# A change to a kernel

A Trainium2 kernel in raw Bass. Each change is traced through the code before it is run; then its result is given, and at the end why.

## The inputs

The reference program's inputs, by name, type and shape:

~~~text
L0_attn_x: float32 [8, 256, 128]
L0_attn_Wq: float32 [128, 128]
L0_attn_bq: float32 [128]
L0_attn_Wkd: float32 [128, 64]
L0_attn_bkd: float32 [64]
L0_attn_Wku: float32 [32, 256]
L0_attn_bku: float32 [256]
L0_attn_Wo: float32 [128, 128]
L0_attn_bo: float32 [128]
L0_ffn_shared_w1: float32 [512, 128]
L0_ffn_shared_b1: float32 [512]
L0_ffn_shared_w2: float32 [128, 512]
L0_ffn_shared_b2: float32 [128]
L0_ffn_router_w: float32 [8, 128]
L0_ffn_router_b: float32 [8]
L0_ffn_spec_w1: float32 [8, 512, 128]
L0_ffn_spec_b1: float32 [8, 512]
L0_ffn_spec_w2: float32 [8, 128, 512]
L0_ffn_spec_b2: float32 [8, 128]
L0_c: float32 [8, 128]
L0_wmod: float32 [128, 768]
L1_attn_alpha: float32 [1, 1, 128]
L1_attn_fc_w: float32 [128, 128]
L1_attn_fc_b: float32 [128]
L1_attn_fc_r_w: float32 [128, 128]
L1_attn_fc_r_b: float32 [128]
L1_attn_fc_i_w: float32 [128, 128]
L1_attn_fc_i_b: float32 [128]
L1_attn_fc_gate_w: float32 [128, 128]
L1_attn_fc_gate_b: float32 [128]
L1_attn_norm_w: float32 [128]
L1_attn_norm2_w: float32 [128]
L1_attn_mlp_gate_w: float32 [384, 128]
L1_attn_mlp_gate_b: float32 [384]
L1_attn_mlp_fc_w: float32 [384, 128]
L1_attn_mlp_fc_b: float32 [384]
L1_attn_out_w: float32 [128, 384]
L1_attn_out_b: float32 [128]
L1_ffn_Wg: float32 [128, 8]
L1_ffn_W1: float32 [8, 128, 256]
L1_ffn_W3: float32 [8, 128, 256]
L1_ffn_W2: float32 [8, 256, 128]
L1_c: float32 [8, 128]
L1_wmod: float32 [128, 768]
~~~

## The kernel

This version passes the check below. Parts that the changes do not touch are left out, as marked.

~~~python
import concourse.bass as bass
from concourse import mybir
from contextlib import ExitStack
TOK, D, BATCHES, SEQ = 2048, 128, 8, 256
BLK, NBLK = 512, 4
HEADS, HD, GROUPS = 16, 8, 4
UNITS = BATCHES * GROUPS
E0, F0 = 9, 512
E1, F1 = 8, 256
SCALE = HD ** -0.5
MASKED = -1e30
VECS = dict(bo=1, bq=4, q_sign=1, q_keep=1, k_keep=1, b1=4 * E0, pb=4, gb=3, fb=3,
            outb=1, alpha=1, norm=1, norm2=1, bkd=1, c=16, prio=8)
MATS = dict(wkd=64, wq=512, wo=512, router=8, wg=8, l1=4 * 128 + 3 * 384)
def columns(widths):
    at, out = 0, {}
    for name, width in widths.items():
        out[name] = at
        at += width
    return out, at
VAT, VN = columns(VECS)
MAT_AT, MN = columns(MATS)
def build(nc, xT, wmod, vecs, mats, kmats, rows, b2, w0, w1, comb0, comb1, outT):
    f32, r32, bf16 = mybir.dt.float32, mybir.dt.float32r, mybir.dt.bfloat16
    ALU, ACT, AX = mybir.AluOpType, mybir.ActivationFunctionType, mybir.AxisListType
    ctx = ExitStack()
    with ctx:
        def sb(name, shape, dt=f32):
            return ctx.enter_context(nc.sbuf_tensor(name, shape, dt))
        def sem(name):
            return ctx.enter_context(nc.semaphore(name))
        def f(ap):
            return ap.bitcast(f32)
        def blk(tile, t, n=BLK):
            return tile[:, t * n:(t + 1) * n]
        X = sb("X", [128, TOK])
        HN = sb("HN", [128, TOK])
        HH = sb("HH", [128, TOK], r32)
        HL = sb("HL", [128, TOK], r32)
        XC = sb("XC", [128, TOK])
        STAT = sb("STAT", [128, TOK])
        AR = sb("AR", [128, 17408])
        RA = sb("RA", [128, 8192], r32)
        WS = sb("WS", [128, 1024])
        WH = sb("WH", [128, 2, 1024], r32)
        WL = sb("WL", [128, 2, 1024], r32)
        V = sb("V", [128, VN])
        M = sb("M", [128, MN])
        LH = sb("LH", [128, MATS["l1"]], r32)
        LL = sb("LL", [128, MATS["l1"]], r32)
        KM = sb("KM", [65, 640])
        ROWS = sb("ROWS", [128, 136])
        B2 = sb("B2", [E0, 128])
        MOD = sb("MOD", [128, 2, 6, 8])
        MC = sb("MC", [128, 2, 2, 8])
        GS = sb("GS", [128, 2, 2, 8])
        GA = sb("GA", [128, 2, 2, 8])
        MG = sb("MG", [128, 2, 2, 8])
        BI = sb("BI", [128, 2, 4])
        SC = sb("SC", [128, 16])
        CON = sb("CON", [128, 4])
        OND = sb("OND", [128, 128])
        IDF = sb("IDF", [128, 128])
        IDB = sb("IDB", [128, 128], bf16)
        MQ = sb("MQ", [128, 256])
        MKK = sb("MKK", [128, 128], bf16)
        SP = sb("SP", [128, 4])
        PS = ctx.enter_context(nc.psum_tensor("PS", [128, 8, 512], f32))
        def vec(name, i=0):
            return V[:, VAT[name] + i:VAT[name] + i + 1]
        def mat(name, i=0, n=128):
            return M[:, MAT_AT[name] + i * n:MAT_AT[name] + (i + 1) * n]
        WMOD = AR[:, 0:1536]
        ON = AR[:, 0:8192].rearrange("p (g n) -> p g n", g=4)
        LAT = AR[0:65, 8192:10240]
        VALL = AR[:, 10240:12288].rearrange("p (i c) -> p i c", i=16)
        PR = AR[:, 12288:15360].rearrange("p (r j n) -> p r j n", r=2, j=4)
        VX = AR[:, 15360:17408].rearrange("p (b k n) -> p b k n", b=2, k=2)
        QKX = RA[:, 0:2048].rearrange("p (g k n) -> p g k n", g=4, k=2)
        QX, KX = QKX[:, :, 0, :], QKX[:, :, 1, :]
        QM = RA[:, 2048:2560].rearrange("p (r n) -> p r n", r=2)
        QKR = RA[:, 2560:3072].rearrange("p (k n) -> p k n", k=2)
        MASKED_S = STAT[:, 0:1024].rearrange("p (q j n) -> p q j n", q=2, j=2)
        QKT = sb("QKT", [128, 2, 256])
        KEPT = sb("KEPT", [128, 4])
        SIGNED = sb("SIGNED", [128, 4])
        NM = sb("NM", [128, 8])
        MP = sb("MP", [128, 2, 128], r32)
        OT = sb("OT", [128, 2, 256])
        SU = sb("SU", [128, 2, 256])
        G = AR[:, 0:2048].rearrange("p (c n) -> p c n", c=4)
        SG = AR[:, 2048:3072].rearrange("p (c n) -> p c n", c=2)
        YW = AR[:, 3072:4096].rearrange("p (r n) -> p r n", r=2)
        ACC = AR[:, 4096:6144]
        WB = AR[:, 6144:10240].rearrange("p (r n) -> p r n", r=2)
        CT = AR[:, 10240:12288]
        GH = RA[:, 0:4096].rearrange("p (r c n) -> p r c n", r=2, c=4)
        GL = RA[:, 4096:8192].rearrange("p (r c n) -> p r c n", r=2, c=4)
        R_, I_, GATE, HS, A_, SA = (AR[:, 2048 * i:2048 * (i + 1)] for i in range(6))
        H2 = AR[:, 12288:14336]
        GG = AR[:, 14336:15872].rearrange("p (c n) -> p c n", c=3)
        PF = AR[:, 15872:17408].rearrange("p (c n) -> p c n", c=3)
        RT = {n: AR[:, 12288 + 128 * i:12416 + 128 * i].rearrange("p (i e) -> p i e", e=8)
              for i, n in enumerate(("lg", "e", "k1", "k2", "e2", "w"))}
        RM = {n: sb("RM_" + n, [128, 16]) for n in ("m", "m1", "km1", "m2", "km2", "den")}
        COMB = sb("COMB", [128, 16, E0])
        in_x = [sem(f"in_x{t}") for t in range(NBLK)]
        in_vec, in_mod, in_mats, in_k, in_rows = map(sem, ("in_vec", "in_mod", "in_mats", "in_k", "in_rows"))
        const_done, ident_done, silu_done, mod_psum, mod_done, gate_done, sp_done = map(
            sem, ("const_done", "ident_done", "silu_done", "mod_psum", "mod_done", "gate_done", "sp_done"))
        mean_done, cen_done, sq_done, var_done, lnv_done, rstd_done, nrm_done, hn_done, hh_done, hl_done = map(
            sem, ("mean_done", "cen_done", "sq_done", "var_done", "lnv_done", "rstd_done", "nrm_done",
                  "hn_done", "hh_done", "hl_done"))
        x_upd, y_scaled = sem("x_upd"), sem("y_scaled")
        out_done = sem("out_done")
        kd_done, lat_done, v_psum, vall_done, ones_done = map(
            sem, ("kd_done", "lat_done", "v_psum", "vall_done", "ones_done"))
        (proj_done, qk_evac, qx_ready, s_done, max_done, mp_ready, mt_done, qm_ready, st_done,
         exp_done, pv_done, ot_done, su_done, ls_done, rsx_done, on_done, vx_ready, wo_done) = map(
            sem, ("proj_done", "qk_evac", "qx_ready", "s_done", "max_done", "mp_ready",
                  "mt_done", "qm_ready", "st_done", "exp_done", "pv_done", "ot_done", "su_done",
                  "ls_done", "rsx_done", "on_done", "vx_ready", "wo_done"))
        l1_split = sem("l1_split")
        x_part = sem("x_part")
        qk_bias = sem("qk_bias")
        bias_done = sem("bias_done")
        flipped = sem("flipped")
        latent_one = sem("latent_one")
        p1_psum, p1_done, a_done, sa_done, hsi_done, sqrt_done, s_ready, scan_done, hs2_mul, hs2_done = map(
            sem, ("p1_psum", "p1_done", "a_done", "sa_done", "hsi_done", "sqrt_done", "s_ready", "scan_done",
                  "hs2_mul", "hs2_done"))
        ln_done = sem("ln_done")
        mlp_psum, gg_done, pf_done, ph_done, pl_done, z_psum, z_done = map(
            sem, ("mlp_psum", "gg_done", "pf_done", "ph_done", "pl_done", "z_psum", "z_done"))
        def moe_sems(n):
            names = ("logits", "lg", "exps", "rstep", "comb", "combT", "ct", "stored", "b2_psum", "acc_init",
                     "gate_psum", "first_gates", "w_in", "split", "wb_in0", "wb_in1", "h", "act", "prod", "gh", "lo", "y", "ymul", "acc")
            return {k: sem(f"moe{n}_{k}") for k in names}
        moe = [moe_sems(0), moe_sems(1)]
        block = ctx.enter_context(nc.Block())
        def values_of(b0, kt, a, b):
            return VX[:, b0 % 2, kt, :].rearrange("p (h c) -> p h c", c=32)[:, :, a:b]
        def centred(k):
            return {0: 0, 1: 1, 2: 2, 5: 3}[k]
        turns = [(2, 0), (2, 1), (3, 0), (2, 2), (3, 1), (2, 3), (3, 2), (3, 3)]
        def norm_at(k, t):
            return 8 + turns.index((k, t)) if k in (2, 3) else 4 * k + t
        projected = [(p, t) for t in range(NBLK) for p in (0, 1, 3)] + [(2, t) for t in range(NBLK)]
        def evacuated(i):
            return sum(p != 3 for p, _ in projected[:i + 1])
        def mean_bank(k, t):
            return 4 + t if k == 2 else t
        def variance_bank(k, t):
            if k in (2, 3):
                return 4 + t
            return 6 + t % 2 if k == 4 else 4 + norm_at(k, t) % 2
        def split_at(k):
            return {1: 0, 3: 1, 4: 2, 5: 3}[k]
        @block.sync
        def _(sp):
            sp.dma_start(V[:, :], vecs).then_inc(in_vec, 16)
            for t in range(NBLK):
                sp.dma_start(blk(X, t), blk(xT, t)).then_inc(in_x[t], 16)
            sp.dma_start(WMOD, wmod).then_inc(in_mod, 16)
            sp.dma_start(KM[:, :], kmats).then_inc(in_k, 16)
            sp.dma_start(M[:, :], mats).then_inc(in_mats, 16)
            sp.dma_start(ROWS[:, :], rows).then_inc(in_rows, 16)
            sp.dma_start(B2[:, :], b2).then_inc(in_rows, 16)
            for n, (w, comb, ne, width) in enumerate(((w0, comb0, E0, 1024), (w1, comb1, E1, 768))):
                s = moe[n]
                for e in range(2):
                    if e == 1:
                        sp.wait_ge(s["split"], 2)
                    elif n == 1:
                        sp.wait_ge(moe[0]["split"], 2 * E0)
                    sp.dma_start(WS[:, 0:width], w[e, :, :]).then_inc(s["w_in"], 16)
                sp.wait_ge(s["ct"], 4)
                sp.dma_start(comb, CT[0:ne, :]).then_inc(s["stored"], 16)
                sp.wait_ge(s["stored"], 16)
                for e in range(n, 2):
                    sp.dma_start(WB[:, e, :], comb[e:e + 1, :].to_broadcast([128, TOK])).then_inc(s[f"wb_in{e}"], 16)
                def later(e, slot):
                    sp.wait_ge(s["split"], 2 * e)
                    sp.dma_start(WS[:, 0:width], w[bass.ds(e, 1), :, :].rearrange("a p n -> p (a n)")).then_inc(s["w_in"], 16)
                    sp.wait_ge(s["ymul"], (4 if n == 0 else 8) * (e - 1))
                    sp.dma_start(WB[:, slot, :], comb[bass.ds(e, 1), :].to_broadcast([128, TOK])).then_inc(s[f"wb_in{slot}"], 16)
                with sp.Fori(0, 3) as it:
                    for u in range(2):
                        later(2 * it + 2 + u, u)
                if ne == 9:
                    later(8, 0)
            for t in range(NBLK):
                sp.wait_ge(x_upd, 4 * 3 + t + 1)
                sp.dma_start(blk(outT, t), blk(X, t)).then_inc(out_done, 16)
            sp.wait_ge(out_done, 16 * NBLK)
        @block.gpsimd
        def _(gp):
            gp.memset(CON[:, 0:1], 1e-5).then_inc(const_done, 1)
            gp.memset(CON[:, 1:2], 1e-6).then_inc(const_done, 1)
            gp.memset(CON[:, 2:3], 1.0).then_inc(const_done, 1)
            gp.memset(OND[:, :], 1.0 / D).then_inc(const_done, 1)
            for m in (IDF, IDB, MQ, MKK, MP):
                gp.memset(f(m[:]) if m is MP else m[:], 0.0).then_inc(ident_done, 1)
            gp.wait_ge(ident_done, 5)
            for m in (IDF, IDB):
                gp.affine_select(out=m[:, :], in_=m[:, :], compare_op=ALU.not_equal, fill=1.0, base=0,
                                 pattern=[[-1, 128]], channel_multiplier=1).then_inc(ident_done, 1)
            gp.affine_select(out=MQ[:, 128:256], in_=MQ[:, 128:256], compare_op=ALU.is_ge, fill=MASKED, base=0,
                             pattern=[[-1, 128]], channel_multiplier=1).then_inc(ident_done, 1)
            gp.affine_select(out=MKK[:, :], in_=MKK[:, :], compare_op=ALU.is_ge, fill=MASKED, base=0,
                             pattern=[[1, 128]], channel_multiplier=-1).then_inc(ident_done, 1)
            for b0 in range(2):
                gp.memset(VX[:, b0, :, :], 0.0).then_inc(ones_done, 1)
            gp.wait_ge(ones_done, 2)
            for b0 in range(2):
                for kt in range(2):
                    gp.memset(values_of(b0, kt, 16, 24), 1.0).then_inc(ones_done, 1)
            gp.wait_ge(in_k, 16)
            km = KM[:, 0:512].rearrange("p (h r c) -> p h r c", r=4, c=8)
            gp.tensor_scalar(km[:, :, 0:2, :], km[:, :, 0:2, :], -1.0, 0.0, ALU.mult, ALU.add).then_inc(flipped, 1)
            gp.tensor_scalar(km[:, :, 3, :], km[:, :, 3, :], -1.0, 0.0, ALU.mult, ALU.add).then_inc(flipped, 1)
            gp.wait_ge(in_mats, 16)
            qm = M[:, MAT_AT["wq"]:MAT_AT["wq"] + 512].rearrange("p (h r c) -> p h r c", r=4, c=8)
            gp.tensor_scalar(qm[:, :, 0, :], qm[:, :, 0, :], -1.0, 0.0, ALU.mult, ALU.add).then_inc(flipped, 1)
            gp.tensor_scalar(qm[:, :, 2:4, :], qm[:, :, 2:4, :], -1.0, 0.0, ALU.mult, ALU.add).then_inc(flipped, 1)
            lm = M[:, MAT_AT["l1"]:MAT_AT["l1"] + MATS["l1"]]
            gp.tensor_scalar(LH[:, :], lm, 1.0, 0.0, ALU.mult, ALU.add).then_inc(l1_split, 1)
            gp.wait_ge(l1_split, 1)
            gp.tensor_tensor(out=LL[:, :], in0=lm, in1=f(LH[:, :]), op=ALU.subtract).then_inc(l1_split, 1)
            def split_weights(n, e, slot, width):
                s = moe[n]
                gp.tensor_scalar(WH[:, slot, 0:width], WS[:, 0:width], 1.0, 0.0, ALU.mult, ALU.add)\
                  .then_inc(s["split"], 1)
                gp.wait_ge(s["split"], 2 * e + 1)
                gp.tensor_tensor(out=WL[:, slot, 0:width], in0=WS[:, 0:width], in1=f(WH[:, slot, 0:width]),
                                 op=ALU.subtract).then_inc(s["split"], 1)
            def split_hidden(k, src, t):
                if k in (3, 4):
                    gp.wait_ge(nrm_done, norm_at(k, t) + 1)
                else:
                    gp.wait_ge(hn_done, 8 * centred(k) + 2 * t + 2)
                gp.tensor_scalar(blk(HH, t), blk(src, t), 1.0, 0.0, ALU.mult, ALU.add).then_inc(hh_done, 1)
            def experts(n, ne, width):
                s = moe[n]
                def acc(m, t, e=None):
                    gp.wait_ge(s["ymul"], m + 1)
                    if e is not None:
                        gp.wait_ge(s["w_in"], 16 * (e + 1))
                        gp.wait_ge(s["y"], m + 3)
                    if not isinstance(m, int) or m > 0:
                        gp.wait_ge(s["acc"], m)
                    gp.tensor_tensor(out=blk(ACC, t), in0=blk(ACC, t), in1=YW[:, t % 2, :], op=ALU.add)\
                      .then_inc(s["acc"], 1)
                gp.wait_ge(s["acc_init"], 4)
                for m in range(8):
                    acc(m, m % 4, 2 + m // 4 if m % 4 == 1 else None)
                    if m % 4 == 1:
                        split_weights(n, 2 + m // 4, m // 4, width)
                with gp.Fori(1, 3) as it:
                    for u in range(8):
                        acc(8 * it + u, u % 4, 2 * it + 2 + u // 4 if u % 4 == 1 else None)
                        if u % 4 == 1:
                            split_weights(n, 2 * it + 2 + u // 4, u // 4, width)
                for m in range(24, 32):
                    acc(m, m % 4, 8 if m == 25 and ne == 9 else None)
                    if m == 25 and ne == 9:
                        split_weights(n, 8, 0, width)
            def join(n):
                gp.wait_ge(qk_evac, 4 * n + 4)
                if n >= 4:
                    gp.wait_ge(st_done, 2 * n - 6)
                gp.tensor_tensor(out=QKX[:, n % 4, :, :], in0=QKT[:, :, :], in1=f(QKR), op=ALU.subtract)\
                  .then_inc(qx_ready, 2)
            for n in range(3):
                join(n)
            for n in range(UNITS):
                if n + 3 < UNITS:
                    join(n + 3)
            gp.wait_ge(moe[0]["w_in"], 16)
            split_weights(0, 0, 0, 1024)
            for t in range(NBLK):
                split_hidden(1, HN, t)
            for c in range(4):
                gp.wait_ge(moe[0]["act"], 2 * (c + 1))
                gp.tensor_tensor(out=GL[:, 0, c, :], in0=G[:, c, :], in1=f(GH[:, 0, c, :]), op=ALU.subtract)\
                  .then_inc(moe[0]["lo"], 1)
            gp.wait_ge(moe[0]["w_in"], 32)
            split_weights(0, 1, 1, 1024)
            experts(0, E0, 1024)
            gp.wait_ge(moe[0]["y"], 4 * E0)
            for e in range(2):
                gp.wait_ge(moe[1]["w_in"], 16 * (e + 1))
                split_weights(1, e, e, 768)
            for t in range(NBLK):
                split_hidden(3, XC, t)
            for t in range(NBLK):
                split_hidden(4, XC, t)
            for t in range(NBLK):
                for c in range(3):
                    i = 3 * t + c
                    gp.wait_ge(pf_done, i + 1)
                    if t >= 2:
                        gp.wait_ge(z_psum, t - 1)
                    gp.tensor_scalar(GH[:, t % 2, c, :], PF[:, c, :], 1.0, 0.0, ALU.mult, ALU.add)\
                      .then_inc(ph_done, 1)
            for t in range(NBLK):
                split_hidden(5, HN, t)
        @block.scalar
        def _(act):
            def square(k, src, t):
                if k in (0, 1, 2, 5):
                    act.wait_ge(cen_done, 4 * centred(k) + t + 1)
                elif k == 3:
                    act.wait_ge(hn_done, 16 + 2 * t + 2)
                else:
                    act.wait_ge(hs2_done, t + 1)
                if k > 0:
                    act.wait_ge(nrm_done, norm_at(k - 1, t) + 1)
                act.activation(blk(STAT, t), blk(src, t), ACT.Square).then_inc(sq_done, 1)
            def inverse(k, t):
                eps = CON[:, 1:2] if k in (3, 4) else CON[:, 0:1]
                at = norm_at(k, t)
                act.wait_ge(var_done, at + 1)
                act.activation(blk(STAT, t), PS[:, variance_bank(k, t), :], ACT.Ln, bias=eps).then_inc(lnv_done, 1)
                act.wait_ge(lnv_done, at + 1)
                act.activation(blk(STAT, t), blk(STAT, t), ACT.Exp, scale=-0.5).then_inc(rstd_done, 1)
            def norm_stats(k, src):
                act.preload_act_table_set("natural_log_exp_and_others")
                for t in range(NBLK):
                    square(k, src, t)
                    if t > 0:
                        inverse(k, t - 1)
                inverse(k, NBLK - 1)
            def router_exp(n):
                s = moe[n]
                act.wait_ge(s["lg"], 3)
                act.activation(RT["e"][:, :, :], RT["lg"][:, :, :], ACT.Exp).then_inc(s["exps"], 1)
            act.wait_ge(in_vec, 16)
            act.activation(SC[:, :], V[:, VAT["c"]:VAT["c"] + 16], ACT.Silu).then_inc(silu_done, 1)
            norm_stats(0, XC)
            act.activation(SP[:, 0:1], vec("alpha"), ACT.Abs).then_inc(sp_done, 1)
            act.wait_ge(sp_done, 1)
            act.activation(SP[:, 1:2], SP[:, 0:1], ACT.Exp, scale=-1.0).then_inc(sp_done, 1)
            act.wait_ge(sp_done, 2)
            act.wait_ge(const_done, 4)
            act.activation(SP[:, 2:3], SP[:, 1:2], ACT.Ln, bias=CON[:, 2:3]).then_inc(sp_done, 1)
            for t in range(NBLK):
                act.wait_ge(kd_done, t + 1)
                act.activation(LAT[0:64, t * BLK:(t + 1) * BLK], PS[0:64, t, :], ACT.Gelu, bias=vec("bkd")[0:64, :])\
                   .then_inc(lat_done, 1)
            def evac_proj(n, g):
                if isinstance(n, int) and n == 0:
                    act.wait_ge(qk_bias, 2)
                act.wait_ge(proj_done, n + 1)
                if not (isinstance(n, int) and n == 0):
                    act.wait_ge(qx_ready, 2 * n)
                act.activation(QKT[:, 0, :], PS[:, 6, 0:256], ACT.Identity,
                               bias=KEPT[:, g:g + 1], scale=vec("q_keep")).then_inc(qk_evac, 1)
                act.activation(QKR[:, 0, :], PS[:, 6, 0:256], ACT.Identity,
                               bias=SIGNED[:, g:g + 1]).then_inc(qk_evac, 1)
                act.activation(QKT[:, 1, :], PS[:, 6, 256:512], ACT.Copy, scale=vec("k_keep")).then_inc(qk_evac, 1)
                act.activation(QKR[:, 1, :], PS[:, 6, 256:512], ACT.Copy).then_inc(qk_evac, 1)
            def exps(n, n0):
                for h in range(2):
                    act.wait_ge(st_done, 2 * n + h + 1)
                    if n0 >= 2:
                        act.wait_ge(pv_done, n - 1)
                    act.activation(PR[:, n0 % 2, 2 * h:2 * h + 2, :], PS[:, 2 + 2 * h:4 + 2 * h, 0:384],
                                   ACT.Exp, scale=SCALE).then_inc(exp_done, 1)
            def evac_out(n, n0):
                act.wait_ge(pv_done, n + 1)
                if n0 >= 2:
                    act.wait_ge(on_done, n - 1)
                act.activation(OT[:, n0 % 2, :], PS[:, 7, 0:256], ACT.Copy).then_inc(ot_done, 1)
            def recip(n, n0):
                act.wait_ge(su_done, n + 1)
                act.activation(SU[:, n0 % 2, :], SU[:, n0 % 2, :], ACT.Ln).then_inc(ls_done, 1)
                act.wait_ge(ls_done, n + 1)
                act.activation(SU[:, n0 % 2, :], SU[:, n0 % 2, :], ACT.Exp, scale=-1.0).then_inc(rsx_done, 1)
            def step(n0, it=0):
                n = n0 + 8 * it
                if n0 >= 2:
                    evac_out(n - 2, n0 - 2)
                exps(n, n0)
                if n0 + 3 < UNITS:
                    evac_proj(n + 3, (n0 + 3) % 4)
                if n0 >= 2:
                    recip(n - 2, n0 - 2)
            act.preload_act_table_set("natural_log_exp_and_others")
            evac_proj(0, 0)
            evac_proj(1, 1)
            evac_proj(2, 2)
            for n in range(4):
                step(n)
            with act.Fori(0, 3) as it:
                for u in range(8):
                    step(4 + u, it)
            for n in range(28, UNITS):
                step(n)
            evac_out(30, 30)
            recip(30, 30)
            square(1, XC, 0)
            square(1, XC, 1)
            evac_out(31, 31)
            recip(31, 31)
            inverse(1, 0)
            square(1, XC, 2)
            inverse(1, 1)
            inverse(1, 2)
            square(1, XC, 3)
            inverse(1, 3)
            router_exp(0)
            s = moe[0]
            def gelus(m, m0, e):
                for c in range(4):
                    act.wait_ge(s["h"], 4 * m + c + 1)
                    if m0 >= 1:
                        act.wait_ge(s["lo"], 4 * m - 4 + c + 1)
                    if m0 >= 2:
                        act.wait_ge(s["y"], m - 1)
                    if m0 % 4 == 0 and c == 0:
                        act.wait_ge(bias_done, e + 1)
                    bias = BI[:, m0 // 4 % 2, c:c + 1]
                    act.activation(G[:, c, :], PS[:, c, :], ACT.Gelu_apprx_tanh, bias=bias).then_inc(s["act"], 1)
                    act.activation(GH[:, m0 % 2, c, :], PS[:, c, :], ACT.Gelu_apprx_tanh, bias=bias)\
                       .then_inc(s["act"], 1)
                    if m0 % 4 == 3 and c == 0 and m0 < 35:
                        act.activation(BI[:, (m0 // 4 + 1) % 2, :], V[:, bass.ds(VAT["b1"] + 4 * e + 4, 4)],
                                       ACT.Copy).then_inc(bias_done, 1)
            act.activation(BI[:, 0, :], V[:, VAT["b1"]:VAT["b1"] + 4], ACT.Copy).then_inc(bias_done, 1)
            for m in range(8):
                gelus(m, m, m // 4)
            with act.Fori(1, 4) as it:
                for u in range(8):
                    gelus(8 * it + u, 8 + u, 2 * it + u // 4)
            for m in range(32, 36):
                gelus(m, m, 8)
            square(2, XC, 0)
            act.preload_act_table_set("natural_log_exp_and_others")
            square(2, XC, 1)
            inverse(2, 0)
            inverse(2, 1)
            square(3, HN, 0)
            square(2, XC, 2)
            inverse(3, 0)
            square(3, HN, 1)
            inverse(2, 2)
            square(2, XC, 3)
            inverse(3, 1)
            inverse(2, 3)
            for t in (2, 3):
                square(3, HN, t)
                inverse(3, t)
            for i, (p, t) in enumerate(projected):
                if p == 3:
                    continue
                act.wait_ge(p1_psum, i + 1)
                func = (ACT.Sigmoid, ACT.Sigmoid, ACT.Gelu)[p]
                act.activation(blk((R_, I_, GATE)[p], t), PS[:, i % 8, :], func, bias=vec("pb", p))\
                   .then_inc(p1_done, 1)
            act.preload_act_table_set("natural_log_exp_and_others")
            act.wait_ge(sp_done, 5)
            for t in range(NBLK):
                act.wait_ge(p1_done, evacuated(projected.index((0, t))))
                act.activation(blk(A_, t), blk(R_, t), ACT.Exp, scale=SP[:, 3:4]).then_inc(a_done, 1)
            def root(t):
                act.wait_ge(sa_done, 2 * t + 2)
                act.activation(blk(SA, t), blk(SA, t), ACT.Ln).then_inc(ln_done, 1)
                act.wait_ge(ln_done, t + 1)
                act.activation(blk(SA, t), blk(SA, t), ACT.Exp, scale=0.5).then_inc(sqrt_done, 1)
            root(0)
            root(1)
            square(4, H2, 0)
            root(2)
            inverse(4, 0)
            square(4, H2, 1)
            root(3)
            inverse(4, 1)
            for t in (2, 3):
                square(4, H2, t)
                inverse(4, t)
            act.preload_act_table_set("gelu_and_others")
            for t in range(NBLK):
                for c in range(3):
                    i = 3 * t + c
                    act.wait_ge(mlp_psum, i + 1)
                    if t >= 1:
                        act.wait_ge(pf_done, i - 2)
                    act.activation(GG[:, c, :], PS[:, c, :], ACT.Gelu, bias=vec("gb", c)).then_inc(gg_done, 1)
            act.preload_act_table_set("natural_log_exp_and_others")
            square(5, XC, 0)
            square(5, XC, 1)
            inverse(5, 0)
            square(5, XC, 2)
            inverse(5, 1)
            square(5, XC, 3)
            inverse(5, 2)
            inverse(5, 3)
            router_exp(1)
            s1 = moe[1]
            def silu(m, c):
                act.wait_ge(s1["h"], 2 * m + c + 1)
                if m >= 1:
                    act.wait_ge(s1["prod"], 2 * m - 2 + c + 1)
                act.activation(SG[:, c, :], PS[:, c, :], ACT.Silu).then_inc(s1["act"], 1)
            def upper1(m, c):
                act.wait_ge(s1["ymul"], 2 * m + c + 1)
                if m >= 2:
                    act.wait_ge(s1["y"], m - 1)
                act.activation(GH[:, m % 2, c, :], G[:, c, :], ACT.Copy).then_inc(s1["gh"], 1)
            def upper_weights1(e):
                act.wait_ge(s1["w_in"], 16 * (e + 1))
                act.wait_ge(s1["y"], 4 * e - 4)
                act.activation(WH[:, e % 2, 0:768], WS[:, 0:768], ACT.Copy).then_inc(s1["split"], 1)
            def copy_gates(t):
                act.wait_ge(s1["gate_psum"], t + 1)
                act.activation(WB[:, 0, t * BLK:(t + 1) * BLK], PS[:, 4 + t, :], ACT.Copy)                   .then_inc(s1["first_gates"], 1)
            def copy_rows(t):
                act.wait_ge(s1["combT"], t + 1)
                act.activation(CT[0:E1, t * BLK:(t + 1) * BLK], PS[0:E1, 6 + t % 2, :], ACT.Copy)                   .then_inc(s1["ct"], 1)
            silu(0, 0)
            for m in range(4 * E1):
                silu(m, 1)
                if m == 0:
                    copy_gates(0)
                    copy_rows(0)
                    copy_gates(1)
                upper1(m, 0)
                if m == 0:
                    copy_rows(1)
                if m + 1 < 4 * E1:
                    silu(m + 1, 0)
                if m < 2:
                    (copy_rows, copy_gates)[m](2)
                upper1(m, 1)
                if m < 2:
                    (copy_rows, copy_gates)[m](3)
                if m % 4 == 1 and 4 <= m < 4 * E1 - 4:
                    upper_weights1(m // 4 + 1)
        @block.vector
        def _(dve):
            def centre(k, t):
                dve.wait_ge(mean_done, 4 * centred(k) + t + 1)
                dve.tensor_tensor(out=blk(XC, t), in0=blk(X, t), in1=PS[:, mean_bank(k, t), :], op=ALU.subtract)\
                   .then_inc(cen_done, 1)
            def normalise(k, t):
                layer, which = k // 2 if k < 5 else 1, {0: 0, 1: 1, 2: 0, 5: 1}[k]
                dve.wait_ge(rstd_done, norm_at(k, t) + 1)
                dve.tensor_tensor(out=blk(HN, t), in0=blk(XC, t), in1=blk(STAT, t), op=ALU.mult)\
                   .then_inc(nrm_done, 1)
                dve.wait_ge(nrm_done, norm_at(k, t) + 1)
                for b in (2 * t, 2 * t + 1):
                    dve.tensor_scalar(blk(HN, b, SEQ), blk(HN, b, SEQ), MC[:, layer, which, b:b + 1],
                                      MOD[:, layer, 3 * which, b:b + 1], ALU.mult, ALU.add)\
                       .then_inc(hn_done, 1)
            def rms(k, src, weight, t):
                dve.wait_ge(rstd_done, norm_at(k, t) + 1)
                dve.scalar_tensor_tensor(out=blk(XC, t), in0=blk(src, t), scalar=vec(weight),
                                         in1=blk(STAT, t), op0=ALU.mult, op1=ALU.mult)\
                   .then_inc(nrm_done, 1)
            def rest(k, src, t):
                dve.wait_ge(hh_done, 4 * split_at(k) + t + 1)
                dve.tensor_tensor(out=blk(HL, t), in0=blk(src, t), in1=f(blk(HH, t)), op=ALU.subtract)\
                   .then_inc(hl_done, 1)
            def residual_acc(n, s, ne, t):
                dve.wait_ge(s["acc"], 4 * ne - 3 + t)
                for b in (2 * t, 2 * t + 1):
                    ins = dve.scalar_tensor_tensor(out=blk(X, b, SEQ), in0=blk(ACC, b, SEQ),
                                                   scalar=MG[:, n, 1, b:b + 1], in1=blk(X, b, SEQ),
                                                   op0=ALU.mult, op1=ALU.add)
                ins.then_inc(x_upd, 1)
            def residual_experts(t):
                dve.wait_ge(moe[0]["acc"], 4 * E0 - 7 + t)
                for b in (2 * t, 2 * t + 1):
                    ins = dve.scalar_tensor_tensor(out=blk(X, b, SEQ), in0=blk(ACC, b, SEQ),
                                                   scalar=MG[:, 0, 1, b:b + 1], in1=blk(X, b, SEQ),
                                                   op0=ALU.mult, op1=ALU.add)
                ins.then_inc(x_part, 1)
            def residual_shared(t):
                dve.wait_ge(x_part, t + 1)
                dve.wait_ge(moe[0]["y"], 4 * E0 - 3 + t)
                for b in (2 * t, 2 * t + 1):
                    ins = dve.scalar_tensor_tensor(out=blk(X, b, SEQ), in0=PS[:, 4 + t, (b % 2) * SEQ:(b % 2 + 1) * SEQ],
                                                   scalar=MG[:, 0, 1, b:b + 1], in1=blk(X, b, SEQ),
                                                   op0=ALU.mult, op1=ALU.add)
                ins.then_inc(x_upd, 1)
            def route(n, ne):
                s = moe[n]
                count = [0]
                lg, e, k1, k2, e2, w = (RT[k][:, :, :] for k in ("lg", "e", "k1", "k2", "e2", "w"))
                m, m1, km1, m2, km2, den = (RM[k][:, :] for k in ("m", "m1", "km1", "m2", "km2", "den"))
                prio = V[:, VAT["prio"]:VAT["prio"] + 8].unsqueeze(1).to_broadcast([128, 16, 8])
                def each(x):
                    return x.unsqueeze(2).to_broadcast([128, 16, 8])
                def link(ins, name="rstep"):
                    count[0] += name == "rstep"
                    ins.then_inc(s[name], 1)
                    if name == "rstep":
                        dve.wait_ge(s[name], count[0])
                dve.wait_ge(s["logits"], 1)
                lp = PS[:, 7, 0:128].rearrange("p (i e) -> p i e", e=8)
                if n == 0:
                    rb = ROWS[:, 128:136].unsqueeze(1).to_broadcast([128, 16, 8])
# ... lines 604 to 630 left out
            def moe_scale(s, m, m0, pair):
                slot = m0 // 4 % 2
                dve.wait_ge(s["y"], m + 1)
                dve.wait_ge(s[f"wb_in{slot}"], 16 * (pair + 1))
                if m0 >= 2:
                    dve.wait_ge(s["acc"], m - 1)
                t = m0 % 4
                dve.tensor_tensor(out=YW[:, m0 % 2, :], in0=PS[:, 4 + m0 % 4, :],
                                  in1=WB[:, slot, t * BLK:(t + 1) * BLK], op=ALU.mult).then_inc(s["ymul"], 1)
            dve.memset(LAT[64:65, :], 1.0).then_inc(latent_one, 1)
            dve.wait_ge(in_vec, 16)
            for t in range(NBLK):
                centre(0, t)
            dve.wait_ge(mod_psum, 1)
# ... lines 645 to 657 left out
            dve.scalar_tensor_tensor(out=MG[:, :, :, :].rearrange("p l w b -> p (l w b)"),
                                     in0=GS[:, :, :, :].rearrange("p l w b -> p (l w b)"), scalar=-1.0,
                                     in1=GA[:, :, :, :].rearrange("p l w b -> p (l w b)"),
                                     op0=ALU.add, op1=ALU.mult).then_inc(gate_done, 1)
            for t in range(NBLK):
                normalise(0, t)
            def all_values(j):
                dve.wait_ge(v_psum, j + 1)
                dve.tensor_tensor(out=VALL[:, 4 * j:4 * j + 4, :],
                                  in0=PS[:, 2 + j, :].rearrange("p (i c) -> p i c", i=4),
                                  in1=ROWS[:, 0:128].unsqueeze(1).to_broadcast([128, 4, 128]), op=ALU.add)\
                   .then_inc(vall_done, 1)
            nmv = NM[:, :].rearrange("p (q j) -> p q j", q=2)
            def maxima(n, n0, h):
                dve.wait_ge(s_done, 2 * n + h + 1)
                if h == 0 and n0 >= 1:
                    dve.wait_ge(mp_ready, 2 * n)
                for q, (first, width) in enumerate(((0, 128), (128, 256))):
                    for j in range(2):
                        mm = dve.tensor_tensor_reduce(
                            out=MASKED_S[:, q, j, 0:width], in0=PS[:, j, first:first + width], in1=MQ[:, 256 - width:256],
                            scale=-1.0, scalar=-MASKED, op0=ALU.add, op1=ALU.min,
                            accum_out=NM[:, 4 * q + 2 * h + j:4 * q + 2 * h + j + 1])
                    mm.then_inc(max_done, 1)
            def spread_max(n, n0):
                dve.wait_ge(max_done, 4 * n + 4)
                if n0 >= 1:
                    dve.wait_ge(mt_done, n)
                dve.tensor_copy(MP[:, :, 24::32], nmv).then_inc(mp_ready, 1)
                dve.wait_ge(mp_ready, 2 * n + 1)
                dve.tensor_tensor(out=f(MP[:, :, 25::32]), in0=nmv, in1=f(MP[:, :, 24::32]),
                                  op=ALU.subtract).then_inc(mp_ready, 1)
            def with_max(n, n0):
                dve.wait_ge(mt_done, n + 1)
                if n0 >= 2:
                    dve.wait_ge(st_done, 2 * n - 2)
                dve.tensor_tensor(out=QM[:, n0 % 2, :], in0=f(QX[:, n0 % 4, :]), in1=PS[:, 7, 256:512], op=ALU.add)\
                   .then_inc(qm_ready, 1)
            def spread_sum(n, n0):
                if n0 == 0:
                    dve.wait_ge(ot_done, n + 1)
                dve.stream_shuffle(SU[:, n0 % 2, :], OT[:, n0 % 2, :], [16] * 32).then_inc(su_done, 1)
            def divide(n, n0, it):
                dve.wait_ge(rsx_done, n + 1)
                if n0 + 1 < UNITS:
                    dve.wait_ge(ot_done, n + 2)
                if n0 >= 1:
                    dve.wait_ge(on_done, n)
                dve.tensor_tensor(out=ON[:, n0 % 4, bass.ds((2 * it + n0 // 4) * SEQ, SEQ)],
                                  in0=OT[:, n0 % 2, :], in1=SU[:, n0 % 2, :], op=ALU.mult).then_inc(on_done, 1)
            def place_values(b, b0):
                for kt in range(2):
                    own = VALL[:, bass.ds(2 * b + kt, 1), :].rearrange("p a (h c) -> p (a h) c", c=8)
                    dve.tensor_copy(values_of(b0, kt, 0, 8), own).then_inc(vx_ready, 1)
            def attended(t):
                dve.wait_ge(wo_done, t + 1)
                for b in (2 * t, 2 * t + 1):
                    dve.tensor_scalar(blk(XC, b, SEQ), PS[:, 6, (b % 2) * SEQ:(b % 2 + 1) * SEQ], vec("bo"),
                                      MG[:, 0, 0, b:b + 1], ALU.add, ALU.mult).then_inc(y_scaled, 1)
                dve.wait_ge(y_scaled, 2 * t + 2)
                dve.tensor_tensor(out=blk(X, t), in0=blk(X, t), in1=blk(XC, t), op=ALU.add).then_inc(x_upd, 1)
# ... lines 719 to 772 left out
            normalise(1, 2)
            rest(1, HN, 0)
            rest(1, HN, 1)
            centre(1, 3)
            rest(1, HN, 2)
            normalise(1, 3)
            rest(1, HN, 3)
            route(0, E0)
            s = moe[0]
            for t in range(NBLK):
                dve.wait_ge(s["combT"], t + 1)
                dve.tensor_copy(CT[0:E0, t * BLK:(t + 1) * BLK], PS[0:E0, 6 + t % 2, :]).then_inc(s["ct"], 1)
            def bias_sum(t):
                dve.wait_ge(s["b2_psum"], t + 1)
                dve.tensor_copy(blk(ACC, t), PS[:, 6 + t % 2, :]).then_inc(s["acc_init"], 1)
            def lower0(m, m0, between=None):
                for c in range(4):
                    if between:
                        between[c]()
                    dve.wait_ge(s["act"], 2 * (4 * m + c + 1))
                    if m0 >= 2:
                        dve.wait_ge(s["y"], m - 1)
                    dve.tensor_tensor(out=GL[:, m0 % 2, c, :], in0=G[:, c, :], in1=f(GH[:, m0 % 2, c, :]),
                                      op=ALU.subtract).then_inc(s["lo"], 1)
            dve.wait_ge(s["lo"], 4)
            lower0(1, 1)
            for t in range(NBLK):
                bias_sum(t)
            lower0(2, 2)
# ... lines 802 to 823 left out
            centre(2, 3)
            rms(3, HN, "norm", 0)
            normalise(2, 2)
            rest(3, XC, 0)
            rms(3, HN, "norm", 1)
            normalise(2, 3)
            rest(3, XC, 1)
            rms(3, HN, "norm", 2)
            rest(3, XC, 2)
            rms(3, HN, "norm", 3)
            rest(3, XC, 3)
            for t in range(NBLK):
                i = projected.index((3, t))
                dve.wait_ge(p1_psum, i + 1)
# ... lines 838 to 840 left out
            def one_less_square(t):
                dve.wait_ge(a_done, t + 1)
                dve.scalar_tensor_tensor(out=blk(SA, t), in0=blk(A_, t), scalar=-1.0, in1=blk(A_, t),
                                         op0=ALU.mult, op1=ALU.mult).then_inc(sa_done, 1)
                dve.wait_ge(sa_done, 2 * t + 1)
                dve.tensor_scalar(blk(SA, t), blk(SA, t), 1.0, 1e-37, ALU.add, ALU.max).then_inc(sa_done, 1)
            def recurrence(t):
# ... lines 848 to 857 left out
                dve.wait_ge(hs2_mul, t + 1)
                dve.tensor_tensor(out=blk(H2, t), in0=blk(H2, t), in1=blk(HN, t), op=ALU.add).then_inc(hs2_done, 1)
            one_less_square(0)
            one_less_square(1)
# ... lines 862 to 888 left out
            def mlp_out(t):
                dve.wait_ge(z_psum, t + 1)
                dve.scalar_tensor_tensor(out=blk(XC, t), in0=PS[:, 6 + t % 2, :], scalar=vec("outb"),
                                         in1=blk(H2, t), op0=ALU.add, op1=ALU.add).then_inc(z_done, 1)
                dve.wait_ge(z_done, t + 1)
                for b in (2 * t, 2 * t + 1):
                    ins = dve.scalar_tensor_tensor(out=blk(X, b, SEQ), in0=blk(XC, b, SEQ),
                                                   scalar=MG[:, 1, 0, b:b + 1], in1=blk(X, b, SEQ),
                                                   op0=ALU.mult, op1=ALU.add)
                ins.then_inc(x_upd, 1)
# ... lines 899 to 908 left out
            normalise(5, 1)
            rest(5, HN, 0)
            normalise(5, 2)
            rest(5, HN, 1)
            normalise(5, 3)
            rest(5, HN, 2)
            rest(5, HN, 3)
            route(1, E1)
            s1 = moe[1]
            def product1(m, c):
                dve.wait_ge(s1["act"], 2 * m + c + 1)
                if m >= 1:
                    dve.wait_ge(s1["lo"], 2 * m - 2 + c + 1)
                dve.tensor_tensor(out=G[:, c, :], in0=PS[:, 2 + c, :], in1=SG[:, c, :], op=ALU.mult)\
                   .then_inc(s1["prod"], 1)
            def weigh1(m, c):
                e, t = m // 4, m % 4
                if e == 0:
                    dve.wait_ge(s1["first_gates"], t + 1)
                elif t == 0 and c == 0:
                    dve.wait_ge(s1[f"wb_in{e % 2}"], 16 * ((e + 1) // 2))
                dve.wait_ge(s1["prod"], 2 * m + c + 1)
                dve.tensor_tensor(out=G[:, c, :], in0=G[:, c, :], in1=WB[:, e % 2, t * BLK:(t + 1) * BLK],
                                  op=ALU.mult).then_inc(s1["ymul"], 1)
            def lower1(m, c):
                dve.wait_ge(s1["gh"], 2 * m + c + 1)
                if m >= 2:
                    dve.wait_ge(s1["y"], m - 1)
                dve.tensor_tensor(out=GL[:, m % 2, c, :], in0=G[:, c, :], in1=f(GH[:, m % 2, c, :]),
                                  op=ALU.subtract).then_inc(s1["lo"], 1)
            def lower_weights1(e):
                dve.wait_ge(s1["split"], 2 * e + 1)
                dve.tensor_tensor(out=WL[:, e % 2, 0:768], in0=WS[:, 0:768], in1=f(WH[:, e % 2, 0:768]),
                                  op=ALU.subtract).then_inc(s1["split"], 1)
            product1(0, 0)
            weigh1(0, 0)
            for m in range(4 * E1):
# ... lines 946 to 953 left out
                if m + 1 < 4 * E1:
                    weigh1(m + 1, 0)
            for t in range(NBLK):
                dve.wait_ge(s1["y"], 4 * E1 - 3 + t)
                for b in (2 * t, 2 * t + 1):
# ... lines 959 to 963 left out
        def _(pe):
            def three(out, wh, wl, xh, xl, first, last):
                pe.matmul(out, wh, xh, start=first, stop=False)
                pe.matmul(out, wl, xh, start=False, stop=False)
                return pe.matmul(out, wh, xl, start=False, stop=last)
            def mean(k, t):
                if k == 0:
                    pe.wait_ge(in_x[t], 16)
                else:
                    pe.wait_ge(x_upd, 4 * centred(k) + t - 3)
                if k == 1 and t == 0:
                    pe.wait_ge(max_done, 4 * UNITS)
                elif k == 1 and t == 2:
                    pe.wait_ge(exp_done, 2 * UNITS - 1)
                pe.matmul(PS[:, mean_bank(k, t), :], OND[:, :], blk(X, t), start=True, stop=True).then_inc(mean_done, 1)
# ... lines 979 to 991 left out
            def router(n, t):
                name = ("router", "wg")[n]
                pe.wait_ge(hn_done, 8 * centred((1, 5)[n]) + 2 * t + 2)
                for i in range(4 * t, 4 * t + 4):
                    mm = pe.matmul(PS[:, 7, 8 * i:8 * i + 8], HN[:, 128 * i:128 * i + 128], mat(name, 0, 8),
                                   start=True, stop=True)
                if t == 3:
                    mm.then_inc(moe[n]["logits"], 1)
            def route_out(n, ne, t):
                s = moe[n]
                if t == 0:
                    pe.wait_ge(s["comb"], 2 if ne == 9 else 1)
                if t >= 2:
                    pe.wait_ge(s["ct"], t - 1)
                for i in range(4 * t, 4 * t + 4):
                    mm = pe.transpose(PS[0:ne, 6 + t % 2, 128 * (i % 4):128 * (i % 4) + 128], COMB[:, i, 0:ne],
                                      IDF[:, :])
                mm.then_inc(s["combT"], 1)
            pe.wait_ge(const_done, 4)
            for _ in range(7):
                pe.matmul(PS[:, 7, 0:128], OND[:, :], OND[:, :], start=True, stop=True)
            for t in range(NBLK):
                mean(0, t)
            variance(0, 0)
# ... lines 1016 to 1026 left out
            pe.wait_ge(in_mats, 16)
            for t in range(NBLK):
                pe.wait_ge(hn_done, 2 * t + 2)
                pe.matmul(PS[0:64, t, :], mat("wkd", 0, 64), blk(HN, t), start=True, stop=True)\
                  .then_inc(kd_done, 1)
            def project(n, n0, it):
                g, cols = n0 % 4, bass.ds((2 * it + n0 // 4) * SEQ, SEQ)
                if n0 >= 1:
                    pe.wait_ge(qk_evac, 4 * n)
                pe.matmul(PS[:, 6, 0:256], mat("wq", g), HN[:, cols], start=True, stop=True)
                pe.matmul(PS[:, 6, 256:512], KM[:, 128 * g:128 * g + 128], LAT[:, cols], start=True, stop=True)\
                  .then_inc(proj_done, 1)
            def diagonal(bank):
                return PS[:, bank, :].rearrange("p (a b) -> p a b", b=256)[:, :, 0:128]
            def mask(m):
                return m[:, :].unsqueeze(1).to_broadcast([128, 2, 128])
# ... lines 1043 to 1085 left out
            def out_proj(t):
                pe.wait_ge(on_done, 8 * t + 8)
                if t == 0:
                    pe.wait_ge(qk_evac, 4 * UNITS)
                else:
                    pe.wait_ge(y_scaled, 2 * t)
                for g in range(4):
                    mm = pe.matmul(PS[:, 6, :], mat("wo", g), ON[:, g, t * BLK:(t + 1) * BLK],
                                   start=(g == 0), stop=(g == 3))
                mm.then_inc(wo_done, 1)
            def maxima_t(n, n0):
                pe.wait_ge(mp_ready, 2 * n + 2)
                if n0 >= 3:
                    pe.wait_ge(ot_done, n - 2)
                for q in range(2):
                    mm = pe.transpose(PS[:, 7, 256 + 128 * q:384 + 128 * q], f(MP[:, q, :]), IDF[:, :])
                mm.then_inc(mt_done, 1)
# ... lines 1103 to 1118 left out
            def keep_clock(count, bank=7):
                for _ in range(count):
                    pe.matmul(PS[:, bank, :], LH[:, 0:128], LH[:, 0:512], start=True, stop=True)
# ... lines 1122 to 1171 left out
            def bias_out(t):
                pe.wait_ge(s["ct"], 4)
                if t >= 2:
                    pe.wait_ge(s["acc_init"], t - 1)
                pe.matmul(PS[:, 6 + t % 2, :], B2[:, :], CT[0:E0, t * BLK:(t + 1) * BLK], start=True, stop=True)\
                  .then_inc(s["b2_psum"], 1)
            def hidden0(m, m0, c):
                slot, t = m0 // 4 % 2, m0 % 4
                w = slice(128 * c, 128 * c + 128)
                if m0 >= 1:
                    pe.wait_ge(s["act"], 2 * (4 * m - 3 + c))
                three(PS[:, c, :], WH[:, slot, w], WL[:, slot, w], blk(HH, t), blk(HL, t), True, True)\
                    .then_inc(s["h"], 1)
# ... lines 1185 to 1196 left out
            def step0(m, m0, e_next, ahead=True, between=None):
                if ahead and m0 % 4 == 3:
                    pe.wait_ge(s["split"], 2 * e_next + 2)
                for c in range(4):
                    if ahead:
                        hidden0(m + 1, m0 + 1, c)
                    output0(m, m0, c)
                    if between:
                        between(c)
            def routes_between(c):
                if c == 1 or c == 2:
                    route_out(0, E0, 2 * c - 2)
                    route_out(0, E0, 2 * c - 1)
            def biases_between(c):
                bias_out(c)
            pe.wait_ge(hl_done, 4)
            pe.wait_ge(s["split"], 2)
            for c in range(4):
                hidden0(0, 0, c)
# ... lines 1216 to 1224 left out
            def mean_between(c):
                if c == 2:
                    mean(2, 0)
            def means_between(c):
                if c == 1:
                    mean(2, 1)
                elif c == 3:
                    variance(2, 0)
                    mean(2, 2)
# ... lines 1234 to 1238 left out
            def projections(first, end):
                for i in range(first, end):
                    p, t = projected[i]
                    w = slice(128 * p, 128 * p + 128)
                    pe.wait_ge(hl_done, 4 + t + 1)
                    if i >= 8:
                        pe.wait_ge(p1_done, evacuated(i - 8))
                        if projected[i - 8][0] == 3:
                            pe.wait_ge(hsi_done, projected[i - 8][1] + 1)
                    three(PS[:, i % 8, :], LH[:, w], LL[:, w], blk(HH, t), blk(HL, t), True, True)\
                        .then_inc(p1_psum, 1)
# ... lines 1250 to 1273 left out
            def mlp_output(t):
                if t >= 2:
                    pe.wait_ge(z_done, t - 1)
                else:
                    pe.wait_ge(lnv_done, 20)
                for c in range(3):
                    pe.wait_ge(pl_done, 3 * t + c + 1)
                    w = slice(1280 + 128 * c, 1408 + 128 * c)
                    mm = three(PS[:, 6 + t % 2, :], LH[:, w], LL[:, w], GH[:, t % 2, c, :], GL[:, t % 2, c, :],
                               c == 0, c == 2)
                mm.then_inc(z_psum, 1)
# ... lines 1285 to 1303 left out
            def hidden1(m, c):
                slot, t = m // 4 % 2, m % 4
                if t == 0 and c == 0:
                    pe.wait_ge(s1["split"], 2 * (m // 4) + 2)
                if m >= 1:
                    pe.wait_ge(s1["act"], 2 * m - 1 + c)
# ... lines 1310 to 1315 left out
            def first_gates(t):
                if t >= 2:
                    pe.wait_ge(s1["ct"], t + 1)
                else:
                    pe.wait_ge(s1["comb"], 1)
                for i in range(4 * t, 4 * t + 4):
                    mm = pe.matmul(PS[:, 4 + t, 128 * (i % 4):128 * (i % 4) + 128],
                                   COMB[:, i, 0:1].to_broadcast([128, 128]), IDF[:, :], start=True, stop=True)
                mm.then_inc(s1["gate_psum"], 1)
# ... lines 1325 to 1335 left out
            pe.wait_ge(hl_done, 16)
            pe.wait_ge(s1["split"], 2)
            for c in range(2):
                hidden1(0, c)
# ... lines 1340 to 1353 left out
def layouts(inputs):
# ... lines 1355 to 1357 left out
    def heads(v, parts):
        v = v.reshape(v.shape[:-1] + (4, 4, 1, 8))
        out = np.zeros(v.shape[:-2] + (4, 8), f4)
        out[..., :parts, :] = v
        return out.reshape(out.shape[:-4] + (4, 128))
    vecs = np.zeros((128, VN), f4)
    def put(name, v):
        v = v.reshape(v.shape[0], -1)
        vecs[:v.shape[0], VAT[name]:VAT[name] + v.shape[1]] = v
# ... lines 1367 to 1386 left out
    put("prio", np.tile(np.arange(8, 0, -1, dtype=f4), (128, 1)))
# ... lines 1388 to 1402 left out
    return dict(
# ... lines 1404 to 1408 left out
        rows=np.tile(rows, (128, 1)),
# ... lines 1410 to 1413 left out
def kernel(**inputs):
# ... lines 1415 to 1419 left out
    for name, value in layouts(inputs).items():
        value = np.ascontiguousarray(value)
        arrays[f"in_{name}"] = value
        args.append(nc.dram_tensor(f"in_{name}", value.shape, mybir.dt.from_np(value.dtype),
                                   kind="ExternalInput").ap())
    for n, ne in enumerate((E0, E1)):
        args.append(nc.dram_tensor(f"comb_{n}", (ne, TOK), mybir.dt.float32, kind="Internal").ap())
    args.append(nc.dram_tensor("out_xT", (D, TOK), mybir.dt.float32, kind="ExternalOutput").ap())
# ... lines 1428 to 1431 left out
~~~

## The check

Each version is built for the chip and then run in the instruction-level simulator with its race detector on. The run must end, and the outputs must be finite and agree with the reference within bounds. A version can fail by a data race, a semaphore race, a deadlock, NaN or inf, wrong values, a read of memory that it has not written, or a refusal by the build. The simulator fills memory that was never written with NaN and refuses most reads of bytes that still belong to an earlier tile.

## Change 1, to the kernel above

~~~diff
--- before.py
+++ after.py
@@ -288,11 +288,11 @@
             split_weights(0, 1, 1, 1024)
             experts(0, E0, 1024)
             gp.wait_ge(moe[0]["y"], 4 * E0)
+            for t in range(NBLK):
+                split_hidden(3, XC, t)
             for e in range(2):
                 gp.wait_ge(moe[1]["w_in"], 16 * (e + 1))
                 split_weights(1, e, e, 768)
-            for t in range(NBLK):
-                split_hidden(3, XC, t)
             for t in range(NBLK):
                 split_hidden(4, XC, t)
             for t in range(NBLK):
@@ -447,10 +447,11 @@
             inverse(2, 2)
             square(2, XC, 3)
             inverse(3, 1)
+            square(3, HN, 2)
             inverse(2, 3)
-            for t in (2, 3):
-                square(3, HN, t)
-                inverse(3, t)
+            inverse(3, 2)
+            square(3, HN, 3)
+            inverse(3, 3)
             for i, (p, t) in enumerate(projected):
                 if p == 3:
                     continue
~~~

### Trace

1. Hunk 1 (GpSimd): the four `split_hidden(3, XC, t)` calls move ahead of the two `split_weights(1, e, e, 768)` calls. Touched: XC, HH, `nrm_done`, `hh_done`; WS, WH, WL, `moe[1]["w_in"]`, `moe[1]["split"]`. Hunk 2 (ScalarE): `square(3, HN, 2)` moves ahead of `inverse(2, 3)`; `inverse(3, 2)`, `square(3, HN, 3)` and `inverse(3, 3)` follow in their old order. Touched: STAT blocks 2 and 3, HN, PS banks 6 and 7, `sq_done`, `lnv_done`, `rstd_done`. No new names, shapes or operands.

2. Do the counts still match `turns`? The list gives (2,0)=8, (2,1)=9, (3,0)=10, (2,2)=11, (3,1)=12, (2,3)=13, (3,2)=14, (3,3)=15. Squares now issue as 2/0, 2/1, 3/0, 2/2, 3/1, 2/3, 3/2, 3/3. Inverses issue in the same sequence. Both match the list, so `sq_done`, `lnv_done` and `rstd_done` carry the same numbers as before.

3. Can the moved square wait for ever? `act.wait_ge(hn_done, 16 + 2 * t + 2)` with t=2 needs 22, and `nrm_done` needs `norm_at(2, 2) + 1` = 12. Both come from `normalise(2, 2)`, whose `rstd_done` wait is 12, met by `inverse(2, 2)`, already earlier on ScalarE. The vector queue before it holds `centre(2, 3)` and `rms(3, HN, "norm", 0)`. The first already gates `square(2, XC, 3)`; the second needs `rstd_done` 11, from `inverse(3, 0)`. `rest(3, XC, 0)`, which needs GpSimd, comes after `normalise(2, 2)`. Nothing in this chain needs `inverse(2, 3)`, so no cycle opens here.

4. Does the square overwrite live STAT data? Block 2 was last used by `normalise(2, 2)`, which reads `blk(STAT, t)` and increments `nrm_done` to 12. The wait for 12 closes that. The variance matmul for (2,2) finished before `inverse(2, 2)` passed `var_done` 12. HN block 2 is complete at `hn_done` 22; `normalise(2, 3)` writes only block 3.

5. Can `inverse(2, 3)` take the wrong variance? It waits for `var_done` 14 and reads bank 7. The 15th variance uses bank 6 and may now be pending too. Matmuls complete in program order according to the Trainium skill's TensorE page. The body and calls of `variance` are partly left out; if they follow `turns`, as the `norm_at` counts require, increment 14 belongs to (2,3). The same overlap pattern is printed with `square(2, XC, 1)` before `inverse(2, 0)`. Bank 6 itself was read by `inverse(2, 2)`, whose `rstd_done` 12 precedes `nrm_done` 12 and so the new square: (3,2)'s variance cannot overtake that read if it waits on its own square.

6. The remaining pair: `inverse(3, 2)` needs `var_done` 15, fed by the square already issued. `square(3, HN, 3)` needs `hn_done` 24 and `nrm_done` 14, from `normalise(2, 3)`, which needs `rstd_done` 14 from `inverse(2, 3)`. Before it on VectorE stand `rest(3, XC, 0)` and `rms(3, HN, "norm", 1)`, needing `hh_done` 5 and `rstd_done` 13. The former leads to GpSimd.

7. GpSimd: `split_hidden(3, XC, 0)` waits for `nrm_done` 11, then 13, 15, 16. `hh_done` becomes 5 without first needing `moe[1]["w_in"]`, so that dependency is removed. For 15 and 16 the producers are `rms(3, HN, ..., 2)` and `(…, 3)`, which need `rest(3, XC, 0..2)`, hence `hh_done` 5, 6, 7: each has its split earlier on the queue. No printed producer waits for `moe[1]["split"]`; its PE uses are in `hidden1` and the wait before it, much later.

8. Is HH free? `gp.wait_ge(moe[0]["y"], 4 * E0)` still precedes the splits. Count 36 ends the expert matmuls that read HH and HL. `rest` writes HL only after `hh_done`, so it inherits the guard.

9. The delayed weight splits: sync loads WS once after `moe[0]["split"]` 18, then waits `s["split"]` 2 before the second load. GpSimd waits `w_in` 16, splits to 2, waits 32, splits to 4. Later loads wait for 4, so WS is not overwritten early. `upper_weights1(2)` waits `w_in` 48, which follows that 4, so the increments of `split` stay ordered. WH and WL have no printed reader between the experts stages.

10. Does `split_hidden(4, XC, t)` lose a guard? It waits for `nrm_done` 17 onward, and GpSimd still passes both weight splits first. Those need only sync, which needs only split 2. XC block t is rewritten by `rms(4)` only after `rest(3, XC, t)` has waited for its `hh_done`, covering the GpSimd read.

11. Could earlier HH and HL let `projections` hit banks 6 or 7 too soon? i=6 needs `hl_done` 7, after `rms` (3,2) and its `rstd_done` 15. i=7 uses bank 7 with t=2; what separates it from `inverse(3, 3)` lies in left-out lines, and neither old nor new GpSimd order supplied that guard, so the edit removes nothing there.

12. Weighing: the riskiest new access is the early write of STAT block 2, closed by `act.wait_ge(nrm_done, norm_at(k - 1, t) + 1)`. Counts match and no cycle appears. The forecast is a pass, with the residual risk in the unseen variance and projection interleaving.

Verdict before the run: it passes the check (chance of passing: 89 in 100).

### Result

The version failed with a data race.

~~~text
RaceCondition: Single-core race (core 0)
WRITE(AR) without proper synchronization with prior op WRITE(AR) that updates moe0_wb_in0 to 80, but this WRITE only waited on moe0_wb_in0 >= 64. The prior op is SDMA packets on HWDGE queue of SP (qSPDynamicHW) engines 0,1,2,3,4,5,6,7,8,9,10,11,12,13,14,15 (#28 on engine 0).
Prior Instruction I-120 :  SP DMACopy wait:S[moe0_ymul]>=28 out=[dt.float32@AR_set+6144:[[17408, 128], [1, 2048]]] in=[dt.float32@comb_0_set+16384:[[0, 128], [1, 2048]]] queue=qSPDynamicHW mode=Copy oob_is_err=True cce_op=AluOpType.bypass single_packet=False ant_dge_precooked=True  update:S[moe0_wb_in0]+=16
Current Instruction I-3690 : DVE TensorScalarPtr wait:S[p1_done]>=2 out=[dt.float32@AR_set+6144:[[17408, 128], [1, 512]]] in=[dt.float32@PS_set+1024:[[4096, 128], [1, 512]], dt.float32@V_set+47:[[83, 128], [1, 1]], dt.float32@AR_set+2048:[[17408, 128], [1, 512]]] op0=AluOpType.add reverse0=False op1=AluOpType.mult reverse1=False apply_transpose=False is_tensor_scalar_addr=False is_scalar_tensor_tensor=True is_tensor_tensor_scan=False negate_second_output=False  update:S[hsi_done]++1
~~~

## Trying a fix

Both writes hit AR[:, 6144:8192], which is `WB` slot 0 and `HS`. The prior one is sync's `later(8, 0)`: experts 0, 2, 4, 6, 8 raise `wb_in0` to 80. The current one is VectorE's (3, 0) write of `HS`. Expert 8 is added by `residual_shared` straight from PSUM, so its gates likely never get a `moe_scale` wait, and VectorE stops at 64. Before, GpSimd waited for `moe[1]["w_in"]` 16, a later DMA's strongly ordered count, before `split_hidden(3, XC, t)`; `hh_done`, `hl_done` and the projections carried that to `HS`. Hunk 1 moved the splits ahead of that wait. One repair is to order `HS` after count 80. VectorE's own wait names the hazard directly and leaves GpSimd's new order intact; waiting on GpSimd for `moe[1]["w_in"]` again would restore the weight-load dependency. The other slot's last count, 64 for expert 7, is consumed by scaling.

~~~diff
--- before.py
+++ after.py
@@ -834,4 +834,5 @@
             rms(3, HN, "norm", 3)
             rest(3, XC, 3)
+            dve.wait_ge(moe[0]["wb_in0"], 16 * ((E0 + 1) // 2))
             for t in range(NBLK):
                 i = projected.index((3, t))
~~~

The wait asks for 16 * 5 = 80, the full count of the last slot 0 transfer, before any of the four `HS` writes. Sync issues that transfer after `ymul` 28 and expert 8's weight load, neither of which needs VectorE to pass this point, so no cycle opens and no later increment exists. The residual risk is another access that leaned on the same `w_in` chain, or a fault of hunk 2 in left-out PE lines; neither shows in the printed code. Chance of passing: 90 in 100.

The patched version passed the check.

The pass confirms that ordering `HS` behind count 80 is enough with both hunks in place. The message bears out that VectorE had waited for `moe0_wb_in0` 64 and not 80 at the `HS` write. That scaling consumes the other slot's 64, for expert 7, rests on left-out calls. The patch cures the fault and keeps both hunks. The printed `residual_shared` reads no `WB`, so the broadcast in `later(8, 0)` is another place to mend, if no left-out line reads it. The patched version was not run on a chip.

## Why change 1 failed

The rule that decides the case is on the Trainium skill's DMA page: a semaphore increment lands only after every earlier write of that SDMA engine. The moe[1] weight load follows the broadcast on the SP queue, and with 128 partitions both use all 16 engines, so a wait for that load's full count had covered the broadcast too.

On a chip nothing orders the two writes either, so a late broadcast would overwrite `HS`; an actual corruption is not run, and the time that usually passes between them would probably hide it.

The trace in hindsight. Step 7 is where it went wrong. It wrote that `hh_done` becomes 5 "without first needing `moe[1]["w_in"]`, so that dependency is removed", then tested only for deadlock. It assumed that the wait protected WS and nothing else. Step 9 followed WS, WH and WL but never the other DMA that `later` issues, and step 8 took `moe[0]["y"]` 36 as the guard for HH without asking what else the experts stage leaves in flight. Step 12 then called the early write of STAT block 2 the riskiest new access and forecast a pass; the access that failed, the write of `HS`, is in none of the steps.

Comparing the printed views of AR would have shown the shared bytes: `HS`, its fourth slice of 2048 columns, starts where `WB` does. Step 10 is also incomplete: sync needs `moe[0]["split"]` 18 and `ymul` 28 before it reaches the moe[1] loads, not only split 2; both are met earlier, so its conclusion stands. The patched version passed with hunk 2 unchanged.

To carry over. When a wait on a DMA's semaphore is moved later on an engine, or work is moved ahead of it, list the earlier DMAs of the same queue, and check which reused bytes were ordered after them only through that wait. A wait for such a DMA's own full count helps only where the reuse is ordered after it.
